# A change to a kernel

A Trainium2 kernel in raw Bass. Each change is traced through the code before it is run; then its result is given, and at the end why.

## The inputs

From the reference program:

~~~python
kernel_name = 'mk_conv_preact_d1_conv_nchw256_294fd3'
_drawn_inputs = setup_inputs
def setup_inputs(seed: int = 0):
    np.random.seed(seed)
    _w = jnp.asarray
    def _rec_inputs():
        import jax
        import jax.numpy as jnp
        _gk = jax.random.key(seed)
        x = -0.000125 + 0.9999 * jax.random.normal(jax.random.fold_in(_gk, 1), (32, 256, 64, 64), jnp.float32)
        return x
    x = _rec_inputs()
    def _L0_conv_setup():
        import jax, jax.numpy as jnp
        import numpy as np
        K = 3
        key = jax.random.key(seed)
        k1, k2 = jax.random.split(key)
        B, CIN, COUT, L = (32, 256, 256, 64)
        x = jax.random.normal(k1, (B, CIN, L, L), dtype=jnp.float32)
        rng = jnp.sqrt(jnp.asarray(1.0 / (CIN * K * K), dtype=jnp.float32))
        weight = (jax.random.uniform(k2, (COUT, CIN, K, K), dtype=jnp.float32) - 0.5) * 2.0 * rng
        return {'x': x, 'weight': weight}
    _L0_conv_all = _L0_conv_setup()
    _L0_conv_in = {k: v for k, v in _L0_conv_all.items() if k in ('weight', )}
    del _L0_conv_all
    return {
        "x": x,
        "L0_conv_weight": _L0_conv_in["weight"],
    }
def setup_inputs(seed=0):
    import zlib
    import numpy as np
    out = dict(_drawn_inputs(seed))
    spreads = {}
    factors = {}
    for name, (base, spread) in spreads.items():
        noise = np.random.default_rng([zlib.crc32(name.encode()), seed]).standard_normal(out[name].shape)
        drawn = base * np.exp(spread * noise) if base else spread * noise
        out[name] = jnp.asarray(drawn.astype(out[name].dtype))
    for name, factor in factors.items():
        out[name] = (out[name] * factor).astype(out[name].dtype)
    return out
~~~

## The kernel

This version passes the check below. Parts that the changes do not touch are left out, as marked.

~~~python
import concourse.bass as bass
from concourse import mybir
from contextlib import ExitStack
def groupnorm_conv3x3_residual(nc: bass.Bass, x: bass.AP, weight: bass.AP, out: bass.AP):
    f32, f16, i32 = mybir.dt.float32, mybir.dt.float16, mybir.dt.int32
    ALU = mybir.AluOpType
    ACT = mybir.ActivationFunctionType
    AX = mybir.AxisListType
    IMAGES, C, H, W = x.shape
    P = 128
    CH = C // P
    GROUP = C // 32
    HALF = H // 2
    TILES = HALF // 4
    CT = CH * TILES
    HW2 = W // 2
    NPIX = TILES * W
    NCOL = TILES * HW2
    PIECE = HALF * W
    KW = 3
    UCOL = KW * CH * C
    TAP = CH * C
    GN_EPS = 1e-5
    ROW_SCALE = 32.0
    TAP_SCALE = 2.0 ** 14
    TAP_PART = 24.0
    LAST = IMAGES - 1
    A, B, E0, E5 = range(4)
    PAIR_BANKS = (((0, 1), (2, 3)), ((4, 5), (0, 1)))
    END_BANKS = ((2, 3), (4, 5))
    x_v = x.rearrange("n (c p) (h r) w -> n h c p (r w)", p=P, h=2)
    out_v = out.rearrange("n (c p) (h r) w -> n h c p (r w)", p=P, h=2)
    w_v = weight.rearrange("(c p) i a b -> c p (i a b)", p=P)
    with ExitStack() as ctx:
        def sb(name, shape, dt):
            return ctx.enter_context(nc.sbuf_tensor(name, shape, dt))
        def sem(name):
            return ctx.enter_context(nc.semaphore(name))
# ... lines 39 to 44 left out
        u_hi = sb("u_hi", [P, 4, UCOL], f16)
        u_lo = sb("u_lo", [P, 4, UCOL], f16)
        ue_hi = sb("ue_hi", [P, 2, 4, TAP], f16)
        ue_lo = sb("ue_lo", [P, 2, 4, TAP], f16)
        first = sb("first", [P, CH, 2, NPIX], f32)
        extra = sb("extra", [P, 2, NPIX], f32)
        sumdiff = sb("sumdiff", [P, CH, TILES, 2, W], f32)
# ... lines 52 to 64 left out
        wpow = sb("wpow", [P, CH], f32)
        expmask = sb("expmask", [P, CH], i32)
        wrec = sb("wrec", [P, CH], f32)
        unsc = sb("unsc", [P, 7, CH], f32)
        UNSC = (-4.0, 4.0, 1.0, 2.0, -2.0, 6.0, -6.0)
        FROM_A, MINUS_A, FROM_B, TWICE_B, MINUS_TWICE_B, FROM_E, MINUS_E = range(7)
        wT = [v_hi[:, E0:E5 + 1, :].rearrange("p k n -> p (k n)").bitcast(f32)[:, 0:UCOL],
              sumdiff[:, :, :, :, :].rearrange("p c t b w -> p (c t b w)")[:, 0:UCOL],
              first[:, :, :, :].rearrange("p c b n -> p (c b n)")[:, 0:UCOL]]
# ... lines 74 to 78 left out
        tmix = wbuf[:, 0:4 * TAP].rearrange("p (l k n) -> p l k n", l=2, k=2)
        middle = wbuf[:, 2 * UCOL:2 * UCOL + 2 * TAP].rearrange("p (l n) -> p l n", l=2)
        prod = ctx.enter_context(nc.psum_tensor("prod", [P, 8, NPIX], f32))
# ... lines 82 to 94 left out
        tmixed = sem("tmixed")
# ... lines 96 to 99 left out
        u_added = [sem(f"u_added{k}") for k in range(2)]
        outer_added = [sem(f"outer_added{l}") for l in range(2)]
        inner_added = [sem(f"inner_added{l}") for l in range(2)]
# ... lines 103 to 124 left out
        lo_made = sem("lo_made")
        lo_added = [sem(f"lo_added{k}") for k in range(4)]
        first_done = sem("first_done")
        pair_done = sem("pair_done")
        first_ready = sem("first_ready")
        pair_read = sem("pair_read")
        rows_added = sem("rows_added")
        fours_added = sem("fours_added")
        inner_done = sem("inner_done")
        inner_kept = sem("inner_kept")
        end_done = sem("end_done")
        end_read = sem("end_read")
        kept_added = sem("kept_added")
        x_done = sem("x_done")
        def wait_all(eng, *needs):
            needs = [(s, n) for s, n in needs if not isinstance(n, int) or n > 0]
            for s, n in needs:
                if not isinstance(n, int):
                    eng.lower_val(n)
            for s, n in needs:
                eng.wait_ge(s, n)
        def fine_ready(u, k):
            if k == A:
                return (lo_made, CH) if isinstance(u, int) and u == 0 else (lo_added[A], 16 * u)
            return (lo_added[k], 16 * u + 16)
        def kept(c):
            return first[:, 0] if c == 0 else extra
        block = ctx.enter_context(nc.Block())
        @block.sync
        def _(sp):
            def load(i, par, h, c):
                sp.dma_start(xbuf[:, par, h, c, :], x_v[i, h, c]).then_inc(x_loaded[h][c], 16)
            def image(i, par, more):
                for h in range(2):
                    for c in range(CH):
                        sp.wait_ge(x_done, 4 * i + 2 * h + c + 1)
                        sp.dma_start(out_v[i, h, c], xbuf[:, par, h, c, :]).then_inc(stored[h][c], 16)
                    for c in range(CH if more else 0):
                        wait_all(sp, (stored[h][c], 16 * i + 16), (x_loaded[h][c], 16 * i + 32))
                        load(i + 2, par, h, c)
            for c in range(CH):
                sp.dma_start(wraw[c], w_v[c]).then_inc(w_loaded[c], 16)
            for c in range(CH):
                for h in range(2):
                    load(0, 0, h, c)
            for h in range(2):
                if h == 1:
                    for l in range(2):
                        sp.wait_ge(inner_added[l], 16)
                for c in range(CH):
                    sp.wait_ge(x_loaded[h][c], 16)
                    load(1, 1, h, c)
            with sp.Fori(0, IMAGES // 2 - 1) as two:
                image(2 * two, 0, True)
                image(2 * two + 1, 1, True)
            image(LAST - 1, 0, False)
            image(LAST, 1, False)
            for h in range(2):
                for c in range(CH):
                    sp.wait_ge(stored[h][c], 16 * IMAGES)
        @block.gpsimd
        def _(pool):
            pool.memset(ident[:, :], 0.0).then_inc(const_step, 1)
            pool.memset(zrow[:, :, :], 0.0)
            edges = diff[:, :, :, :, :].rearrange("p c t r w -> p (c t r) w")
            pool.memset(edges[:, :, 0:1], 0.0)
            pool.memset(edges[:, :, W + 1:W + 2], 0.0)
            pool.memset(sums[:, :], 0.0)
            pool.memset(squares[:, :], 0.0)
            pool.wait_ge(const_step, 1)
            pool.affine_select(out=ident[:, :], in_=ident[:, :], compare_op=ALU.not_equal, fill=1.0,
                               base=0, pattern=[[-1, P]], channel_multiplier=1).then_inc(const_ready, 1)
            def add_weights(n, dst, src, done):
                pool.wait_ge(u_minus, n)
                pool.dma_start(dst, src, accum_op=ALU.add).then_inc(done, 16)
            def add_item(n):
                pool.wait_ge(nhi_ready, n)
                pool.dma_start(v_lo[:, item_kind(n), :], item[:, n % 2, :],
                               accum_op=ALU.add).then_inc(lo_added[item_kind(n)], 16)
            for k in range(2):
                add_weights(k + 1, u_lo[:, 2 + k, :], fours[k], u_added[k])
            for l in range(2):
                add_weights(3 + l, ue_lo[:, l, 0:2, :],
                            wT[2 * l].rearrange("p (b n) -> p b n", b=KW)[:, 0:3:2, :], outer_added[l])
            add_item(1)
            add_item(2)
            for l in range(2):
                add_weights(5 + l, ue_lo[:, l, 2:4, :], tmix[:, l], inner_added[l])
            for n in range(3, 8 * IMAGES):
                pool.wait_ge(nhi_ready, n)
                pool.dma_start(v_lo[:, item_kind(n), :], item[:, n % 2, :],
                               accum_op=ALU.add).then_inc(lo_added[item_kind(n)], 16)
        @block.scalar
        def _(act):
            def add_up(i, par, h, c):
                before = 2 * c + h if isinstance(i, int) and i == 0 else 4 * i + 2 * h + c
                wait_all(act, (x_loaded[h][c], 16 * (i + 1)), (squares_ready, CH * i), (sums_ready, before))
                nc.scalar.activation(xbuf[:, par, h, c, :], xbuf[:, par, h, c, :], ACT.Copy,
                                     accum_out=sums[:, CH * h + c:CH * h + c + 1]).then_inc(sums_ready, 1)
            def square_up(i, par, c):
                wait_all(act, (negmean_ready, i + 1), (squares_ready, CH * i + c), (diff_ready, 2 * i))
                nc.scalar.activation(xn[:, :, 1:HALF + 1, :].rearrange("p c r w -> p c (r w)"),
                                     xbuf[:, par, :, c, :], ACT.Square, bias=negmean[:, c:c + 1],
                                     accum_out=squares[:, c:c + 1]).then_inc(squares_ready, 1)
            def root_up(i):
                act.wait_ge(variance_ready, i + 1)
                nc.scalar.activation(gn[:, 1, :], gn[:, 0, :], ACT.Sqrt).then_inc(root_ready, 1)
            def norm_edges(i, h):
                wait_all(act, (diff_ready, 2 * i + h), (gain_ready, i + 1 if h == 0 else 0))
                if h == 1:
                    nc.scalar.activation(xn[:, :, 0, :], xn[:, :, HALF, :], ACT.Copy).then_inc(edge_copied, 1)
                    act.wait_ge(edge_copied, i + 1)
                nc.scalar.activation(xn[:, :, 0 if h == 0 else HALF + 1, :], zrow[:, :, :], ACT.Copy)
            def norm_rows(i, par, h, c):
                ins = nc.scalar.activation(xn[:, c, 1:HALF + 1, :].rearrange("p r w -> p (r w)"),
                                           xbuf[:, par, h, c, :], ACT.Identity,
                                           bias=shift[:, c:c + 1], scale=gain[:, c:c + 1])
                if h == 0:
                    ins = nc.scalar.activation(xn[:, c, HALF + 1, :], xbuf[:, par, 1, c, 0:W], ACT.Identity,
                                               bias=shift[:, c:c + 1], scale=gain[:, c:c + 1])
                ins.then_inc(norm_ready, 1)
            def normalise(i, par, h):
                norm_edges(i, h)
                norm_rows(i, par, h, 0)
                norm_rows(i, par, h, 1)
            def minus_high(u, k):
                n = 4 * u + k
                free = (pair_done, 4 * u + 2 * k - 2) if k < E0 else (end_done, 4 * u)
                wait_all(act, (rows_ready, n + 1), free)
                nc.scalar.activation(v_lo[:, k, :], item[:, k % 2, :], ACT.Copy,
                                     scale=-1.0).then_inc(nhi_ready, 1)
            def high(u, k):
                nc.scalar.activation(v_hi[:, k, :], item[:, k % 2, :], ACT.Copy).then_inc(hi_ready, 1)
            def copy_first(u, k, c):
                bank = prod[:, PAIR_BANKS[k][c][0], :]
                slot = ((x_done, 2 * u - 1) if c == 0 else (pair_read, 4 * u)) if k == A else \
                    (pair_read, 4 * u + c + 1)
                wait_all(act, (first_done, 4 * u + 2 * k + c + 1), slot)
                ins = nc.scalar.activation(first[:, c, 0, :], bank, ACT.Copy,
                                           scale=unsc[:, FROM_A if k == A else FROM_B, c:c + 1])
                if k == B:
                    ins = nc.scalar.activation(first[:, c, 1, :], bank, ACT.Copy,
                                               scale=unsc[:, TWICE_B, c:c + 1])
                ins.then_inc(first_ready, 1)
            def keep_inner(u, c):
                b0 = END_BANKS[c][0]
                m = prod[:, b0:b0 + 2, :].rearrange("p j (s n) -> p j s n", s=2)
                f = kept(c)[:, :, :].rearrange("p j (s n) -> p j s n", s=2)
                wait_all(act, (inner_done, 2 * u + c + 1),
                         (pair_read, 4 * u + 3) if c == 0 else (x_done, 2 * u))
                nc.scalar.activation(f[:, :, 0, :], m[:, :, 1, :], ACT.Copy, scale=unsc[:, MINUS_E, c:c + 1])
                nc.scalar.activation(f[:, :, 1, :], m[:, :, 0, :], ACT.Copy,
                                     scale=unsc[:, FROM_E, c:c + 1]).then_inc(inner_kept, 1)
            def unit(i, par, h, last=False):
                u = 2 * i + h
                stats = not last
                ahead = not (last and h == 1)
                if h == 0 and stats:
                    add_up(i + 1, 1 - par, 0, 0)
                copy_first(u, A, 0)
                minus_high(u, E0)
                if h == 1 and stats:
                    root_up(i + 1)
                high(u, E0)
                if h == 0 and stats:
                    add_up(i + 1, 1 - par, 0, 1)
                copy_first(u, A, 1)
                minus_high(u, E5)
                if h == 1 and stats:
                    norm_edges(i + 1, 0)
                    norm_rows(i + 1, 1 - par, 0, 0)
                high(u, E5)
                if h == 1 and stats:
                    norm_rows(i + 1, 1 - par, 0, 1)
                if h == 0 and stats:
                    add_up(i + 1, 1 - par, 1, 0)
                copy_first(u, B, 0)
                if h == 0 and stats:
                    add_up(i + 1, 1 - par, 1, 1)
                if ahead:
                    minus_high(u + 1, A)
                    high(u + 1, A)
                copy_first(u, B, 1)
                keep_inner(u, 0)
                keep_inner(u, 1)
                if ahead:
                    minus_high(u + 1, B)
                    high(u + 1, B)
                if h == 0 and stats:
                    square_up(i + 1, 1 - par, 0)
                    square_up(i + 1, 1 - par, 1)
                if h == 1 and not last:
                    normalise(i + 1, 1 - par, 1)
            def unit_first():
                norm_edges(0, 1)
                norm_rows(0, 0, 1, 0)
                act.wait_ge(outer_added[1], 16)
                act.wait_ge(tmixed, 2)
                copy_first(0, A, 0)
                norm_rows(0, 0, 1, 1)
                act.wait_ge(u_added[0], 16)
                minus_high(0, E0)
                act.wait_ge(outer_added[0], 16)
                act.wait_ge(tmixed, 1)
                high(0, E0)
                for l in range(2):
                    act.wait_ge(tmixed, l + 1)
                    high_weights(ue_hi[:, l, 2:4, :], tmix[:, l], 1.0)
                    minus_weights(ue_lo[:, l, 2:4, :], tmix[:, l])
                copy_first(0, A, 1)
                minus_high(0, E5)
                high(0, E5)
                add_up(1, 1, 0, 0)
                copy_first(0, B, 0)
                minus_high(1, A)
                copy_first(0, B, 1)
                keep_inner(0, 0)
                high(1, A)
                keep_inner(0, 1)
                add_up(1, 1, 0, 1)
                add_up(1, 1, 1, 0)
                add_up(1, 1, 1, 1)
                minus_high(1, B)
                high(1, B)
                square_up(1, 1, 0)
                square_up(1, 1, 1)
            def image(i, par, last=False):
                if isinstance(i, int) and i == 0:
                    unit_first()
                else:
                    unit(i, par, 0, last)
                unit(i, par, 1, last)
            def minus_weights(dst, src):
                nc.scalar.activation(dst, src, ACT.Copy, scale=-1.0).then_inc(u_minus, 1)
            def high_weights(dst, src, factor):
                nc.scalar.activation(dst, src, ACT.Copy, scale=factor).then_inc(u_hi_ready, 1)
            act.wait_ge(const_ready, 1)
            nc.scalar.activation(extra[:, 0, 0:1], zrow[:, 0, 0:1], ACT.Sqrt).then_inc(table_ready, 1)
            act.wait_ge(table_ready, 1)
            act.wait_ge(wrec_ready, 1)
            nc.scalar.activation(wraw[0], wraw[0], ACT.Copy, scale=wrec[:, 0:1]).then_inc(w_scaled_act, 1)
            for c in range(CH):
                for h in range(2):
# ... lines 368 to 384 left out
            nc.scalar.activation(v_hi[:, A, part:2 * part], item[:, 0, part:2 * part],
                                 ACT.Copy).then_inc(hi_ready, 1)
            act.wait_ge(mixed, 6)
            high_weights(u_hi[:, 3, :], fours[1], 1.0)
            for k in range(2):
                minus_weights(u_lo[:, 2 + k, :], fours[k])
            outer_taps = [wT[2 * l].rearrange("p (b n) -> p b n", b=KW)[:, 0:3:2, :] for l in range(2)]
            for l in range(2):
                high_weights(ue_hi[:, l, 0:2, :], outer_taps[l], 1.0)
                minus_weights(ue_lo[:, l, 0:2, :], outer_taps[l])
            for l in range(2):
                nc.scalar.activation(middle[:, l, :], wT[2 * l][:, TAP:2 * TAP], ACT.Copy,
                                     scale=0.5).then_inc(middle_ready, 1)
            minus_high(0, B)
            high(0, B)
# ... lines 400 to 402 left out
            image(LAST, 1, last=True)
        @block.tensor
        def _(pe):
            def pair(u, k, c, first_unit=False):
                if first_unit and c == 0 and k == A:
                    pe.wait_ge(u_ready, 2)
                if first_unit and c == 0 and k == B:
                    for n in range(2):
                        pe.wait_ge(u_added[n], 16)
                halves = first_unit and k == A and c == 0
                if c == 0 and not halves:
                    wait_all(pe, (hi_ready, 4 * u + k + 1), fine_ready(u, k))
                if k == A:
                    free = (pair_read, 4 * u) if c == 0 else (end_read, 2 * u - 1)
                else:
                    free = (end_read, 2 * u) if c == 0 else (pair_read, 4 * u + 1)
                wait_all(pe, free)
                hi, lo = (v[:, k, :].rearrange("p (c t j w) -> p c t j w", c=CH, t=TILES, j=2)
                          for v in (v_hi, v_lo))
                for b in range(2):
                    bank = prod[:, PAIR_BANKS[k][c][b], :].rearrange("p (t w) -> p t w", w=W)
                    n = 0
                    taps = [(kw, ci) for kw in (1, 0, 2) for ci in range(CH)]
                    if halves:
                        taps = [(kw, ci) for ci in range(CH) for kw in (1, 0, 2)]
                    for kw, ci in taps:
                        if halves and b == 0 and kw == 1:
                            pe.wait_ge(lo_made, ci + 1)
                        o0, o1 = max(0, 1 - kw), W - max(0, kw - 1)
                        col = (kw * CH + ci) * C + c * P
                        for w, v in ((u_hi, hi), (u_hi, lo), (u_lo, hi)):
                            ins = nc.tensor.matmul(bank[:, :, o0:o1], w[:, 2 * k + b, col:col + P],
                                                   v[:, ci, :, b, o0 + kw - 1:o1 + kw - 1],
                                                   start=(n == 0), stop=(n == 3 * KW * CH - 1))
                            n += 1
                    ins.then_inc(first_done if b == 0 else pair_done, 1)
            def end_terms(l, c, q, half, opens, closes):
                hi, lo = (v[:, E0 + l, :].rearrange("p (q c n) -> p q c n", q=4, c=CH) for v in (v_hi, v_lo))
                bank = prod[:, END_BANKS[c][l], half * NCOL:(half + 1) * NCOL]
                n = 0
                for ci in range(CH):
                    col = ci * C + c * P
                    for w, v in ((ue_hi, hi), (ue_hi, lo), (ue_lo, hi)):
                        ins = nc.tensor.matmul(bank, w[:, l, q, col:col + P], v[:, q, ci, :],
                                               start=(opens and n == 0),
                                               stop=(closes and n == 3 * CH - 1), skip_group_check=True)
                        n += 1
                return ins
            def inner(u, first_unit=False):
                for c in range(CH):
                    wait_all(pe, (pair_read, 4 * u + 2 + c))
                    for l in range(2):
                        if c == 0:
                            wait_all(pe, (hi_ready, 4 * u + E0 + l + 1), fine_ready(u, E0 + l))
                            if first_unit:
                                pe.wait_ge(outer_added[l], 16)
                                pe.wait_ge(inner_added[l], 16)
                        end_terms(l, c, 2, 0, True, False)
                        ins = end_terms(l, c, 3, 1, False, False)
                    ins.then_inc(inner_done, 1)
            def outer(u):
                for c in range(CH):
                    pe.wait_ge(inner_kept, 2 * u + c + 1)
                    for l in range(2):
                        end_terms(l, c, 0, 0, False, True)
                        ins = end_terms(l, c, 1, 1, False, True)
                        ins.then_inc(end_done, 1)
            def unit(i, h, last=False, first=False):
                u = 2 * i + h
                first_unit = first and h == 0
                stats = not last
                pair(u, A, 0, first_unit)
                pair(u, A, 1)
                pair(u, B, 0, first_unit)
                pair(u, B, 1)
                inner(u, first_unit)
                outer(u)
            def image(i, last=False, first=False):
                unit(i, 0, last, first)
                unit(i, 1, last, first)
            pe.wait_ge(const_ready, 1)
            def turn(tap, c):
                for ci in range(CH):
# ... lines 486 to 504 left out
        def _(dve):
# ... lines 506 to 517 left out
            def centre(i):
                dve.wait_ge(sums_ready, 4 * (i + 1))
                group_total(sums[:, :], 8 * i, -1.0)
                nc.vector.tensor_tensor(negmean[:, :], total[:, 0:CH], total[:, CH:2 * CH],
                                        ALU.add).then_inc(negmean_ready, 1)
            GN_STEPS = 4
            def variance(i):
                wait_all(dve, (squares_ready, CH * (i + 1)), (norm_ready, 2 * CH * i))
                group_total(squares[:, :], 8 * i + 4, 1.0)
                nc.vector.tensor_scalar(gn[:, 0, :], total[:, 0:CH], GN_EPS, None,
                                        ALU.add).then_inc(variance_ready, 1)
            def make_gain(i):
                step = GN_STEPS * i
                var, root, y, t = (gn[:, n, :] for n in range(4))
                dve.wait_ge(root_ready, i + 1)
                nc.vector.reciprocal(y, root).then_inc(gn_step, 1)
                dve.wait_ge(gn_step, step + 1)
                nc.vector.tensor_tensor(t, var, y, ALU.mult).then_inc(gn_step, 1)
                dve.wait_ge(gn_step, step + 2)
                nc.vector.tensor_tensor(root, t, y, ALU.mult).then_inc(gn_step, 1)
                dve.wait_ge(gn_step, step + 3)
                nc.vector.tensor_scalar(t, root, -0.5 * ROW_SCALE, 1.5 * ROW_SCALE, ALU.mult,
                                        ALU.add).then_inc(gn_step, 1)
                dve.wait_ge(gn_step, step + 4)
                nc.vector.tensor_tensor(gain[:, :], t, y, ALU.mult).then_inc(gain_made, 1)
                dve.wait_ge(gain_made, i + 1)
                nc.vector.tensor_tensor(shift[:, :], negmean[:, :], gain[:, :],
                                        ALU.mult).then_inc(gain_ready, 1)
# ... lines 546 to 553 left out
            def rows_a(u):
                set_free(u, A)
                v = item[:, A % 2, :].rearrange("p (c t m) -> p c t m", c=CH, t=TILES)
                for c in range(CH):
                    wait_all(dve, (norm_ready, CH * u + c + 1))
                    tiles = xn[:, c, 1:1 + HALF, :].rearrange("p (t r) w -> p t (r w)", r=4)
                    lower, upper = tiles[:, :, 0:2 * W], tiles[:, :, 2 * W:4 * W]
                    ins = nc.vector.scalar_tensor_tensor(v[:, c], lower, -4.0, upper, ALU.mult, ALU.add)
                ins.then_inc(pq_ready, 1)
                pq = item[:, A % 2, :].rearrange("p (n j w) -> p n j w", j=2, w=W)
                dve.wait_ge(pq_ready, u)
                nc.vector.tensor_tensor(pq[:, :, 0, :], pq[:, :, 1, :], pq[:, :, 0, :],
                                        ALU.add).then_inc(sum_ready, 1)
                dve.wait_ge(sum_ready, u)
                nc.vector.scalar_tensor_tensor(pq[:, :, 1, :], pq[:, :, 1, :], 2.0, pq[:, :, 0, :], ALU.mult,
                                               ALU.subtract).then_inc(rows_ready, 1)
# ... lines 570 to 597 left out
            def rows_b(u):
                wait_all(dve, (rows_ready, 4 * u), (norm_ready, CH * u + CH))
                flat = diff[:, :, :, :, :].rearrange("p c t r w -> p c (t r) w")
                nc.vector.tensor_tensor(flat[:, :, :, 1:W + 1], xn[:, :, 2:HALF + 2, :], xn[:, :, 0:HALF, :],
                                        ALU.subtract).then_inc(diff_ready, 1)
                set_free(u, B)
                v = item[:, B % 2, :].rearrange("p (n j w) -> p n j w", j=2, w=W)
                d1, d2 = dif[:, :, 1, 1:W + 1], dif[:, :, 2, 1:W + 1]
                dve.wait_ge(diff_ready, u + 1)
                nc.vector.scalar_tensor_tensor(v[:, :, 0, :], d1, 2.0, d2, ALU.mult, ALU.add)
                nc.vector.scalar_tensor_tensor(v[:, :, 1, :], d1, -2.0, d2, ALU.mult,
                                               ALU.add).then_inc(rows_ready, 1)
            def rows_end(u, l):
                k, r = E0 + l, 3 * l
                wait_all(dve, (rows_ready, 4 * u + k))
                z = dif[:, :, r, :]
                nc.vector.scalar_tensor_tensor(z, dif[:, :, l, :], -4.0, dif[:, :, l + 2, :], ALU.mult,
                                               ALU.add).then_inc(end_row, 1)
                set_free(u, k)
                v = item[:, k % 2, :].rearrange("p (q n m) -> p q n m", q=4, m=HW2)
                planar = v[:, 0:2]
                left, right = (z[:, :, a:a + W].rearrange("p n (m s) -> p s n m", s=2) for a in (0, 2))
                mid = z[:, :, 1:W + 1].rearrange("p n (m s) -> p s n m", s=2)
                dve.wait_ge(end_row, 2 * u + l + 1)
                nc.vector.tensor_tensor(planar[:, 0], left[:, 0], right[:, 0], ALU.subtract)
                nc.vector.tensor_tensor(planar[:, 1], right[:, 1], left[:, 1], ALU.subtract)
                nc.vector.tensor_tensor(v[:, 2], mid[:, 0], mid[:, 1], ALU.add)
                nc.vector.tensor_tensor(v[:, 3], mid[:, 1], mid[:, 0], ALU.subtract).then_inc(rows_ready, 1)
            def gather_pair(u, k, c):
                m = prod[:, PAIR_BANKS[k][c][1], :].rearrange("p (t w) -> p t w", w=W)
                f = [first[:, c, b, :].rearrange("p (t w) -> p t w", w=W) for b in range(2)]
                pos, neg = (unsc[:, n, c:c + 1] for n in ((FROM_A, MINUS_A) if k == A else (FROM_B, MINUS_TWICE_B)))
                wait_all(dve, (first_ready, 4 * u + 2 * k + c + 1), (pair_done, 4 * u + 2 * k + c + 1),
                         (fours_added, u) if k == A else (rows_added, u + 1))
                nc.vector.scalar_tensor_tensor(sumdiff[:, c, :, 0, :], m, pos, f[0], ALU.mult, ALU.add)
                nc.vector.scalar_tensor_tensor(sumdiff[:, c, :, 1, :], m, neg, f[k],
                                               ALU.mult, ALU.add).then_inc(pair_read, 1)
            both = sumdiff[:, :, :, :, :].rearrange("p c t b w -> p (c t) (b w)")
            def row_pairs(par, h):
                return xbuf[:, par, h].rearrange("p c (t s m) -> p (c t) s m", s=2, m=2 * W)
            def add_a(u, par, h):
                xr = row_pairs(par, h)
                dve.wait_ge(pair_read, 4 * u + 2)
                nc.vector.tensor_tensor(xr, xr, both.unsqueeze(2).broadcast_to([P, CT, 2, 2 * W]),
                                        ALU.add).then_inc(rows_added, 1)
            def add_b(u, par, h):
                xr = row_pairs(par, h)
                dve.wait_ge(pair_read, 4 * u + 4)
                nc.vector.tensor_tensor(xr[:, :, 0, :], xr[:, :, 0, :], both, ALU.add)
                nc.vector.scalar_tensor_tensor(xr[:, :, 1, :], both, 4.0, xr[:, :, 1, :], ALU.mult,
                                               ALU.add).then_inc(fours_added, 1)
            def gather_ends(u, par, h):
                for c in range(CH):
                    b0 = END_BANKS[c][0]
                    wait_all(dve, (inner_kept, 2 * u + c + 1), (end_done, 4 * u + 2 * c + 2))
                    f = kept(c)[:, :, :].rearrange("p j n -> p (j n)")
                    nc.vector.scalar_tensor_tensor(f, prod[:, b0:b0 + 2, :].rearrange("p j n -> p (j n)"),
                                                   unsc[:, FROM_E, c:c + 1], f, ALU.mult,
                                                   ALU.add).then_inc(end_read, 1)
                    xe = xbuf[:, par, h, c, :].rearrange("p (t r m s) -> p r s t m", r=4, m=HW2, s=2)
                    f = kept(c)[:, :, :].rearrange("p j (s t m) -> p j s t m", s=2, m=HW2)
                    wait_all(dve, (end_read, 2 * u + c + 1), (fours_added, u + 1))
                    nc.vector.tensor_tensor(xe[:, 0], xe[:, 0], f[:, 0], ALU.add)
                    nc.vector.tensor_tensor(xe[:, 3], xe[:, 3], f[:, 1], ALU.add).then_inc(x_done, 1)
            def gather_last(u, par, h):
# ... lines 663 to 670 left out
                for c in range(CH):
                    for l in range(2):
                        m = prod[:, END_BANKS[c][l], :].rearrange("p (s t m) -> p s t m", s=2, m=HW2)
                        wait_all(dve, (kept_added, 2 * c + l + 1), (end_done, 4 * u + 2 * c + l + 1))
                        for s in range(2):
                            xs = rows(c)[:, 3 * l, s]
                            ins = nc.vector.scalar_tensor_tensor(xs, m[:, s], unsc[:, FROM_E, c:c + 1], xs, ALU.mult, ALU.add)
                    ins.then_inc(x_done, 1)
            def unit(i, par, h, last=False):
                u = 2 * i + h
                stats = not last
                ahead = not (last and h == 1)
                rows_end(u, 0)
                gather_pair(u, A, 0)
                if h == 1 and stats:
                    variance(i + 1)
                rows_end(u, 1)
                if h == 1 and stats:
                    make_gain(i + 1)
                gather_pair(u, A, 1)
                add_a(u, par, h)
                if ahead:
                    rows_a(u + 1)
                gather_pair(u, B, 0)
                if ahead:
                    rows_b(u + 1)
                gather_pair(u, B, 1)
                add_b(u, par, h)
                if h == 0 and stats:
                    centre(i + 1)
                if ahead:
                    gather_ends(u, par, h)
                else:
                    gather_last(u, par, h)
            def image(i, par, last=False):
                unit(i, par, 0, last)
                unit(i, par, 1, last)
# ... lines 708 to 772 left out
def item_kind(n):
    return n % 4
_INS = ['x', 'L0_conv_weight']
_OUTS = [((32, 256, 64, 64), 'float32')]
def kernel(**inputs):
# ... lines 778 to 783 left out
    for name in _INS:
        a = _np.ascontiguousarray(inputs[name])
        arrays[f"in_{name}_dram"] = a
        args.append(nc.dram_tensor(f"in_{name}_dram", a.shape, _mybir.dt.from_np(a.dtype), kind="ExternalInput").ap())
    for i, (shape, dtype) in enumerate(_OUTS):
        dt = _mybir.dt.from_np(_np.dtype(dtype))
        args.append(nc.dram_tensor(f"out_{i}_dram", shape, dt, kind="ExternalOutput").ap())
# ... lines 791 to 795 left out
~~~

## The check

Each version is built for the chip and then run in the instruction-level simulator with its race detector on. The run must end, and the outputs must be finite and agree with the reference within bounds. A version can fail by a data race, a semaphore race, a deadlock, NaN or inf, wrong values, a read of memory that it has not written, or a refusal by the build. The simulator fills memory that was never written with NaN and refuses most reads of bytes that still belong to an earlier tile.

## Change 1, to the kernel above

~~~diff
--- before.py
+++ after.py
@@ -26,8 +26,8 @@
     TAP_PART = 24.0
     LAST = IMAGES - 1
     A, B, E0, E5 = range(4)
-    PAIR_BANKS = (((0, 1), (2, 3)), ((4, 5), (0, 1)))
-    END_BANKS = ((2, 3), (4, 5))
+    PAIR_BANKS = ((0, 1), (2, 3))
+    END_BANKS = ((4, 5), (6, 7))
     x_v = x.rearrange("n (c p) (h r) w -> n h c p (r w)", p=P, h=2)
     out_v = out.rearrange("n (c p) (h r) w -> n h c p (r w)", p=P, h=2)
     w_v = weight.rearrange("(c p) i a b -> c p (i a b)", p=P)
@@ -65,9 +65,9 @@
         wpow = sb("wpow", [P, CH], f32)
         expmask = sb("expmask", [P, CH], i32)
         wrec = sb("wrec", [P, CH], f32)
-        unsc = sb("unsc", [P, 7, CH], f32)
-        UNSC = (-4.0, 4.0, 1.0, 2.0, -2.0, 6.0, -6.0)
-        FROM_A, MINUS_A, FROM_B, TWICE_B, MINUS_TWICE_B, FROM_E, MINUS_E = range(7)
+        unsc = sb("unsc", [P, 6, CH], f32)
+        UNSC = (-4.0, -8.0, 1.0, 4.0, 6.0, -6.0)
+        FROM_A, TWICE_A, FROM_B, FOUR_B, FROM_E, MINUS_E = range(6)
         wT = [v_hi[:, E0:E5 + 1, :].rearrange("p k n -> p (k n)").bitcast(f32)[:, 0:UCOL],
               sumdiff[:, :, :, :, :].rearrange("p c t b w -> p (c t b w)")[:, 0:UCOL],
               first[:, :, :, :].rearrange("p c b n -> p (c b n)")[:, 0:UCOL]]
@@ -127,6 +127,7 @@
         first_done = sem("first_done")
         pair_done = sem("pair_done")
         first_ready = sem("first_ready")
+        sum_copied = sem("sum_copied")
         pair_read = sem("pair_read")
         rows_added = sem("rows_added")
         fours_added = sem("fours_added")
@@ -148,7 +149,7 @@
                 return (lo_made, CH) if isinstance(u, int) and u == 0 else (lo_added[A], 16 * u)
             return (lo_added[k], 16 * u + 16)
         def kept(c):
-            return first[:, 0] if c == 0 else extra
+            return first[:, c]
         block = ctx.enter_context(nc.Block())
         @block.sync
         def _(sp):
@@ -208,9 +209,10 @@
                             wT[2 * l].rearrange("p (b n) -> p b n", b=KW)[:, 0:3:2, :], outer_added[l])
             add_item(1)
             add_item(2)
-            for l in range(2):
-                add_weights(5 + l, ue_lo[:, l, 2:4, :], tmix[:, l], inner_added[l])
-            for n in range(3, 8 * IMAGES):
+            add_weights(5, ue_lo[:, 0, 2:4, :], tmix[:, 0], inner_added[0])
+            add_item(3)
+            add_weights(6, ue_lo[:, 1, 2:4, :], tmix[:, 1], inner_added[1])
+            for n in range(4, 8 * IMAGES):
                 pool.wait_ge(nhi_ready, n)
                 pool.dma_start(v_lo[:, item_kind(n), :], item[:, n % 2, :],
                                accum_op=ALU.add).then_inc(lo_added[item_kind(n)], 16)
@@ -256,22 +258,21 @@
             def high(u, k):
                 nc.scalar.activation(v_hi[:, k, :], item[:, k % 2, :], ACT.Copy).then_inc(hi_ready, 1)
             def copy_first(u, k, c):
-                bank = prod[:, PAIR_BANKS[k][c][0], :]
-                slot = ((x_done, 2 * u - 1) if c == 0 else (pair_read, 4 * u)) if k == A else \
-                    (pair_read, 4 * u + c + 1)
-                wait_all(act, (first_done, 4 * u + 2 * k + c + 1), slot)
-                ins = nc.scalar.activation(first[:, c, 0, :], bank, ACT.Copy,
-                                           scale=unsc[:, FROM_A if k == A else FROM_B, c:c + 1])
-                if k == B:
-                    ins = nc.scalar.activation(first[:, c, 1, :], bank, ACT.Copy,
-                                               scale=unsc[:, TWICE_B, c:c + 1])
-                ins.then_inc(first_ready, 1)
+                n = 4 * u + 2 * k + c + 1
+                wait_all(act, (first_done, n), (pair_read, 2 * u + k))
+                nc.scalar.activation(extra[:, c, :], prod[:, PAIR_BANKS[k][c], :], ACT.Copy,
+                                     scale=unsc[:, TWICE_A if k == A else FOUR_B, c:c + 1]).then_inc(first_ready, 1)
+            def copy_sum(u, k, c):
+                wait_all(act, (pair_done, 4 * u + 2 * k + c + 1),
+                         (fours_added, u) if k == A else (rows_added, u + 1))
+                nc.scalar.activation(sumdiff[:, c, :, 0, :],
+                                     prod[:, PAIR_BANKS[k][c], :].rearrange("p (t w) -> p t w", w=W), ACT.Copy,
+                                     scale=unsc[:, FROM_A if k == A else FROM_B, c:c + 1]).then_inc(sum_copied, 1)
             def keep_inner(u, c):
                 b0 = END_BANKS[c][0]
                 m = prod[:, b0:b0 + 2, :].rearrange("p j (s n) -> p j s n", s=2)
                 f = kept(c)[:, :, :].rearrange("p j (s n) -> p j s n", s=2)
-                wait_all(act, (inner_done, 2 * u + c + 1),
-                         (pair_read, 4 * u + 3) if c == 0 else (x_done, 2 * u))
+                wait_all(act, (inner_done, 2 * u + c + 1), (x_done, 2 * u + c - 1))
                 nc.scalar.activation(f[:, :, 0, :], m[:, :, 1, :], ACT.Copy, scale=unsc[:, MINUS_E, c:c + 1])
                 nc.scalar.activation(f[:, :, 1, :], m[:, :, 0, :], ACT.Copy,
                                      scale=unsc[:, FROM_E, c:c + 1]).then_inc(inner_kept, 1)
@@ -279,75 +280,79 @@
                 u = 2 * i + h
                 stats = not last
                 ahead = not (last and h == 1)
+                copy_first(u, A, 0)
+                minus_high(u, E0)
+                high(u, E0)
+                copy_first(u, A, 1)
+                minus_high(u, E5)
+                high(u, E5)
+                copy_sum(u, A, 0)
                 if h == 0 and stats:
                     add_up(i + 1, 1 - par, 0, 0)
-                copy_first(u, A, 0)
-                minus_high(u, E0)
+                if h == 1 and stats:
+                    square_up(i + 1, 1 - par, 1)
+                copy_sum(u, A, 1)
+                if h == 0 and stats:
+                    add_up(i + 1, 1 - par, 0, 1)
                 if h == 1 and stats:
                     root_up(i + 1)
-                high(u, E0)
-                if h == 0 and stats:
-                    add_up(i + 1, 1 - par, 0, 1)
-                copy_first(u, A, 1)
-                minus_high(u, E5)
-                if h == 1 and stats:
                     norm_edges(i + 1, 0)
                     norm_rows(i + 1, 1 - par, 0, 0)
-                high(u, E5)
+                copy_first(u, B, 0)
+                if h == 0 and stats:
+                    add_up(i + 1, 1 - par, 1, 0)
                 if h == 1 and stats:
                     norm_rows(i + 1, 1 - par, 0, 1)
-                if h == 0 and stats:
-                    add_up(i + 1, 1 - par, 1, 0)
-                copy_first(u, B, 0)
+                copy_first(u, B, 1)
                 if h == 0 and stats:
                     add_up(i + 1, 1 - par, 1, 1)
                 if ahead:
                     minus_high(u + 1, A)
+                copy_sum(u, B, 0)
+                if ahead:
                     high(u + 1, A)
-                copy_first(u, B, 1)
+                copy_sum(u, B, 1)
                 keep_inner(u, 0)
                 keep_inner(u, 1)
+                if h == 0 and stats:
+                    square_up(i + 1, 1 - par, 0)
                 if ahead:
                     minus_high(u + 1, B)
                     high(u + 1, B)
-                if h == 0 and stats:
-                    square_up(i + 1, 1 - par, 0)
-                    square_up(i + 1, 1 - par, 1)
                 if h == 1 and not last:
                     normalise(i + 1, 1 - par, 1)
             def unit_first():
                 norm_edges(0, 1)
                 norm_rows(0, 0, 1, 0)
-                act.wait_ge(outer_added[1], 16)
-                act.wait_ge(tmixed, 2)
-                copy_first(0, A, 0)
+                act.wait_ge(u_added[1], 16)
+                copy_sum(0, A, 0)
                 norm_rows(0, 0, 1, 1)
+                copy_sum(0, A, 1)
                 act.wait_ge(u_added[0], 16)
                 minus_high(0, E0)
                 act.wait_ge(outer_added[0], 16)
                 act.wait_ge(tmixed, 1)
                 high(0, E0)
-                for l in range(2):
-                    act.wait_ge(tmixed, l + 1)
-                    high_weights(ue_hi[:, l, 2:4, :], tmix[:, l], 1.0)
-                    minus_weights(ue_lo[:, l, 2:4, :], tmix[:, l])
-                copy_first(0, A, 1)
+                inner_weights(0)
+                copy_first(0, B, 0)
                 minus_high(0, E5)
                 high(0, E5)
-                add_up(1, 1, 0, 0)
-                copy_first(0, B, 0)
+                copy_first(0, B, 1)
+                inner_weights(1)
+                copy_sum(0, B, 0)
                 minus_high(1, A)
-                copy_first(0, B, 1)
+                copy_sum(0, B, 1)
+                act.wait_ge(outer_added[1], 16)
                 keep_inner(0, 0)
                 high(1, A)
                 keep_inner(0, 1)
+                add_up(1, 1, 0, 0)
                 add_up(1, 1, 0, 1)
                 add_up(1, 1, 1, 0)
                 add_up(1, 1, 1, 1)
                 minus_high(1, B)
                 high(1, B)
                 square_up(1, 1, 0)
-                square_up(1, 1, 1)
             def image(i, par, last=False):
                 if isinstance(i, int) and i == 0:
                     unit_first()
@@ -358,6 +363,10 @@
                 nc.scalar.activation(dst, src, ACT.Copy, scale=-1.0).then_inc(u_minus, 1)
             def high_weights(dst, src, factor):
                 nc.scalar.activation(dst, src, ACT.Copy, scale=factor).then_inc(u_hi_ready, 1)
+            def inner_weights(l):
+                act.wait_ge(tmixed, l + 1)
+                high_weights(ue_hi[:, l, 2:4, :], tmix[:, l], 1.0)
+                minus_weights(ue_lo[:, l, 2:4, :], tmix[:, l])
             act.wait_ge(const_ready, 1)
             nc.scalar.activation(extra[:, 0, 0:1], zrow[:, 0, 0:1], ACT.Sqrt).then_inc(table_ready, 1)
             act.wait_ge(table_ready, 1)
@@ -388,10 +397,12 @@
             high_weights(u_hi[:, 3, :], fours[1], 1.0)
             for k in range(2):
                 minus_weights(u_lo[:, 2 + k, :], fours[k])
+            copy_first(0, A, 0)
             outer_taps = [wT[2 * l].rearrange("p (b n) -> p b n", b=KW)[:, 0:3:2, :] for l in range(2)]
             for l in range(2):
                 high_weights(ue_hi[:, l, 0:2, :], outer_taps[l], 1.0)
                 minus_weights(ue_lo[:, l, 0:2, :], outer_taps[l])
+            copy_first(0, A, 1)
             for l in range(2):
                 nc.scalar.activation(middle[:, l, :], wT[2 * l][:, TAP:2 * TAP], ACT.Copy,
                                      scale=0.5).then_inc(middle_ready, 1)
@@ -403,39 +414,42 @@
             image(LAST, 1, last=True)
         @block.tensor
         def _(pe):
-            def pair(u, k, c, first_unit=False):
-                if first_unit and c == 0 and k == A:
+            def pair(u, k, first_unit=False):
+                if first_unit and k == A:
                     pe.wait_ge(u_ready, 2)
-                if first_unit and c == 0 and k == B:
+                elif first_unit:
                     for n in range(2):
                         pe.wait_ge(u_added[n], 16)
-                halves = first_unit and k == A and c == 0
-                if c == 0 and not halves:
+                if not (first_unit and k == A):
                     wait_all(pe, (hi_ready, 4 * u + k + 1), fine_ready(u, k))
-                if k == A:
-                    free = (pair_read, 4 * u) if c == 0 else (end_read, 2 * u - 1)
-                else:
-                    free = (end_read, 2 * u) if c == 0 else (pair_read, 4 * u + 1)
-                wait_all(pe, free)
                 hi, lo = (v[:, k, :].rearrange("p (c t j w) -> p c t j w", c=CH, t=TILES, j=2)
                           for v in (v_hi, v_lo))
                 for b in range(2):
-                    bank = prod[:, PAIR_BANKS[k][c][b], :].rearrange("p (t w) -> p t w", w=W)
-                    n = 0
-                    taps = [(kw, ci) for kw in (1, 0, 2) for ci in range(CH)]
-                    if halves:
-                        taps = [(kw, ci) for ci in range(CH) for kw in (1, 0, 2)]
-                    for kw, ci in taps:
-                        if halves and b == 0 and kw == 1:
-                            pe.wait_ge(lo_made, ci + 1)
-                        o0, o1 = max(0, 1 - kw), W - max(0, kw - 1)
-                        col = (kw * CH + ci) * C + c * P
-                        for w, v in ((u_hi, hi), (u_hi, lo), (u_lo, hi)):
-                            ins = nc.tensor.matmul(bank[:, :, o0:o1], w[:, 2 * k + b, col:col + P],
-                                                   v[:, ci, :, b, o0 + kw - 1:o1 + kw - 1],
-                                                   start=(n == 0), stop=(n == 3 * KW * CH - 1))
-                            n += 1
-                    ins.then_inc(first_done if b == 0 else pair_done, 1)
+                    for c in range(CH):
+                        halves = first_unit and k == A and b == 0 and c == 0
+                        bank = prod[:, PAIR_BANKS[k][c], :].rearrange("p (t w) -> p t w", w=W)
+                        done = 4 * u + 2 * k + c
+                        if b == 0:
+                            wait_all(pe, (sum_copied, done - 3))
+                        else:
+                            wait_all(pe, (first_ready, done + 1))
+                        n = 0
+                        taps = [(kw, ci) for kw in (1, 0, 2) for ci in range(CH)]
+                        if halves:
+                            taps = [(kw, ci) for ci in range(CH) for kw in (1, 0, 2)]
+                        for kw, ci in taps:
+                            if halves and kw == 1:
+                                pe.wait_ge(lo_made, ci + 1)
+                            o0, o1 = max(0, 1 - kw), W - max(0, kw - 1)
+                            col = (kw * CH + ci) * C + c * P
+                            for w, v in ((u_hi, hi), (u_hi, lo), (u_lo, hi)):
+                                ins = nc.tensor.matmul(bank[:, :, o0:o1], w[:, 2 * k + b, col:col + P],
+                                                       v[:, ci, :, b, o0 + kw - 1:o1 + kw - 1],
+                                                       start=(b == 0 and n == 0),
+                                                       stop=(b == 1 and n == 3 * KW * CH - 1),
+                                                       skip_group_check=True)
+                                n += 1
+                        ins.then_inc(first_done if b == 0 else pair_done, 1)
             def end_terms(l, c, q, half, opens, closes):
                 hi, lo = (v[:, E0 + l, :].rearrange("p (q c n) -> p q c n", q=4, c=CH) for v in (v_hi, v_lo))
                 bank = prod[:, END_BANKS[c][l], half * NCOL:(half + 1) * NCOL]
@@ -450,7 +464,7 @@
                 return ins
             def inner(u, first_unit=False):
                 for c in range(CH):
-                    wait_all(pe, (pair_read, 4 * u + 2 + c))
+                    wait_all(pe, (end_read, 2 * u + c - 1))
                     for l in range(2):
                         if c == 0:
                             wait_all(pe, (hi_ready, 4 * u + E0 + l + 1), fine_ready(u, E0 + l))
@@ -471,10 +485,8 @@
                 u = 2 * i + h
                 first_unit = first and h == 0
                 stats = not last
-                pair(u, A, 0, first_unit)
-                pair(u, A, 1)
-                pair(u, B, 0, first_unit)
-                pair(u, B, 1)
+                pair(u, A, first_unit)
+                pair(u, B, first_unit)
                 inner(u, first_unit)
                 outer(u)
             def image(i, last=False, first=False):
@@ -623,26 +635,24 @@
                 nc.vector.tensor_tensor(planar[:, 1], right[:, 1], left[:, 1], ALU.subtract)
                 nc.vector.tensor_tensor(v[:, 2], mid[:, 0], mid[:, 1], ALU.add)
                 nc.vector.tensor_tensor(v[:, 3], mid[:, 1], mid[:, 0], ALU.subtract).then_inc(rows_ready, 1)
-            def gather_pair(u, k, c):
-                m = prod[:, PAIR_BANKS[k][c][1], :].rearrange("p (t w) -> p t w", w=W)
-                f = [first[:, c, b, :].rearrange("p (t w) -> p t w", w=W) for b in range(2)]
-                pos, neg = (unsc[:, n, c:c + 1] for n in ((FROM_A, MINUS_A) if k == A else (FROM_B, MINUS_TWICE_B)))
-                wait_all(dve, (first_ready, 4 * u + 2 * k + c + 1), (pair_done, 4 * u + 2 * k + c + 1),
-                         (fours_added, u) if k == A else (rows_added, u + 1))
-                nc.vector.scalar_tensor_tensor(sumdiff[:, c, :, 0, :], m, pos, f[0], ALU.mult, ALU.add)
-                nc.vector.scalar_tensor_tensor(sumdiff[:, c, :, 1, :], m, neg, f[k],
+            def gather_pair(u, k):
+                n = 4 * u + 2 * k + 2
+                total_of, difference = (sumdiff[:, :, :, b, :].rearrange("p c t w -> p (c t) w") for b in range(2))
+                doubled = extra[:, :, :].rearrange("p c (t w) -> p (c t) w", w=W)
+                wait_all(dve, (first_ready, n), (sum_copied, n), (fours_added, u) if k == A else (rows_added, u + 1))
+                nc.vector.scalar_tensor_tensor(difference, total_of, -1.0 if k == A else -2.0, doubled,
                                                ALU.mult, ALU.add).then_inc(pair_read, 1)
             both = sumdiff[:, :, :, :, :].rearrange("p c t b w -> p (c t) (b w)")
             def row_pairs(par, h):
                 return xbuf[:, par, h].rearrange("p c (t s m) -> p (c t) s m", s=2, m=2 * W)
             def add_a(u, par, h):
                 xr = row_pairs(par, h)
-                dve.wait_ge(pair_read, 4 * u + 2)
+                dve.wait_ge(pair_read, 2 * u + 1)
                 nc.vector.tensor_tensor(xr, xr, both.unsqueeze(2).broadcast_to([P, CT, 2, 2 * W]),
                                         ALU.add).then_inc(rows_added, 1)
             def add_b(u, par, h):
                 xr = row_pairs(par, h)
-                dve.wait_ge(pair_read, 4 * u + 4)
+                dve.wait_ge(pair_read, 2 * u + 2)
                 nc.vector.tensor_tensor(xr[:, :, 0, :], xr[:, :, 0, :], both, ALU.add)
                 nc.vector.scalar_tensor_tensor(xr[:, :, 1, :], both, 4.0, xr[:, :, 1, :], ALU.mult,
                                                ALU.add).then_inc(fours_added, 1)
@@ -681,23 +691,19 @@
                 stats = not last
                 ahead = not (last and h == 1)
                 rows_end(u, 0)
-                gather_pair(u, A, 0)
+                rows_end(u, 1)
+                gather_pair(u, A)
                 if h == 1 and stats:
                     variance(i + 1)
-                rows_end(u, 1)
-                if h == 1 and stats:
                     make_gain(i + 1)
-                gather_pair(u, A, 1)
                 add_a(u, par, h)
                 if ahead:
                     rows_a(u + 1)
-                gather_pair(u, B, 0)
-                if ahead:
                     rows_b(u + 1)
-                gather_pair(u, B, 1)
-                add_b(u, par, h)
+                gather_pair(u, B)
                 if h == 0 and stats:
                     centre(i + 1)
+                add_b(u, par, h)
                 if ahead:
                     gather_ends(u, par, h)
                 else:
~~~

### Trace

1. Hunks in order.
 - Pair banks become 0,1 (A) and 2,3 (B); end banks 4..7.
 - `unsc` shrinks to 6 columns with new factors.
 - Semaphore `sum_copied` is new.
 - `kept(c)` becomes `first[:, c]`.
 - Pool: item 3 goes between the two inner weight DMAs.
 - ACT: `copy_first` writes `extra[:, c, :]`; new `copy_sum` writes the sum half of `sumdiff`; `keep_inner` waits change; `unit`, `unit_first` and setup are reordered; `inner_weights` is factored out.
 - PE: `pair` loops b outside c, and b=1 accumulates on b=0; `inner` waits on `end_read`.
 - DVE: one `gather_pair` per k, `pair_read` counts 2 per unit, `centre` moves before `add_b`, `rows_end(u, 1)` before the gather.

2. Arithmetic. Let P0, P1 be the two products. Old A: sum -4P0-4P1, difference -4P0+4P1. New A: the sum is FROM_A(P0+P1); the difference is -1·sum + (-8P0) = -4P0+4P1. Old B: P0+P1 and 2P0-2P1. New B: -2(P0+P1)+4P0 = 2P0-2P1. Both match.

3. PSUM accumulation. `start=(b == 0 and n == 0)` falls on kw=1, where o0=0 and o1=64, so the first matmul covers all 512 columns and sets every bit. The narrower taps and all of b=1 add. Each bank holds one open group, so no other start clears its bits. The Trainium skill's PSUM page permits a synchronised read in mid-group; `copy_first` does that after `first_done`.

4. Bank hand-over. b=1 waits `first_ready` at 4u+2k+c+1, the number `copy_first` produces in the order A0, A1, B0, B1. b=0 waits `sum_copied` at 4u+2k+c-3 = 4(u-1)+2k+c+1, the preceding reader of that same bank. At u=0 the wait drops out; at u=1, k=A, c=0 it is 1; at u=63, k=B, c=1 it is 252. `inner` waits `end_read` 2u+c-1 = 2(u-1)+c+1, the last reader of that c's end banks. No ACT or DVE read overlaps a PE write.

5. `extra`. `copy_first(u, k, ·)` waits `pair_read` 2u+k, exactly the gathers before it. `gather_pair` waits `first_ready` n=4u+2k+2, covering both c. `extra` is [P, 2, 512], and its view merges to [P, 16, 64], like the two `sumdiff` halves. Operands are SBUF on DVE and PSUM to SBUF on ACT, all fp32: legal.

6. `sumdiff`. The sum half is written after `fours_added` u for A (reader `add_b(u-1)`) and after `rows_added` u+1 for B (reader `add_a(u)`). The gather waits `sum_copied`, and the adds wait `pair_read` 2u+1 and 2u+2. Each reader is closed by a completion count.

7. `first`. `keep_inner(u, c)` waits `x_done` 2u+c-1 = 2(u-1)+c+1, which follows the last read of `first[:, c]` in `gather_ends`. It is also `wT[2]`: before `keep_inner(0, 0)` come `outer_added[1]` and `tmixed` 2 (inside `inner_weights(1)`). Closed.

8. Does the first `copy_sum` overwrite `wT[1]` too early? It waits `u_added[1]` and `pair_done` 1, behind `u_ready` 2 and `mixed` 6. Whether `fours` lives there is left out, but both DMA and mixing reads that are visible lie behind these waits. `wT[0]` still has `outer_added[0]` and `tmixed` 1 before `high(0, E0)`, and `u_added[0]` still precedes `minus_high(0, E0)`.

9. Setup order: can `copy_first(0, A, 0)` stall? It needs `first_done` 1, so `u_ready` 2 and `lo_made` 2. The printed second half of `v_hi[:, A]` precedes it. If DVE awaited `middle_ready` before making `lo_made`, there would be a cycle; that DVE setup is left out, as is the place that fills `unsc`. No printed line shows either problem.

10. First unit. ACT: `copy_sum` A0 and A1, `minus_high` E0, `high`, `inner_weights(0)`, `copy_first(0, B, 0)` awaiting `pair_read` 1. DVE does `rows_end` 0 and 1, whose item slots were used by A and B, then the gather; nothing there needs the later ACT work. PE B needs `lo_added[B]` from item 1, and pool reaches it after minus counts 1..4, all earlier on ACT. Pool then meets item 2, minus 5, item 3, minus 6, which is exactly ACT's order. `copy_sum(0, B, 0)` needs `add_a(0)`; `minus_high(1, A)` needs `rows_a(1)`, whose norms were issued. `centre(1)` needs sums 8, issued after `keep_inner(0, 1)`; that needs only PE `inner`, with `end_read` 0. The chain moves.

11. Middle unit u=2i+1. ACT issues `copy_sum(A, 0)`, `square_up(i+1, ·, 1)`, `copy_sum(A, 1)`, then `root_up`. DVE gathers at `sum_copied` 4u+2, then variance finds both squares. Gain lets ACT normalise. `copy_first(B)` needs only the A gather. `rows_a` and `rows_b` of u+1 come before the B gather and need norms already issued and E-kind highs already issued. `copy_sum(B)` needs `add_a`, which DVE runs after gain. No wait points backwards into a later ACT item. In the even unit, four `add_up` calls precede `keep_inner`, so `centre` cannot block it.

12. Does the moved `square_up(·, 1)` trample `xn`? Its scratch is the interior of both channel halves. It waits `diff_ready` 2(i+1), after `rows_b(2i+1)`, and DVE has run `rows_a(2i+1)` before that. `norm_edges(i+1, 0)` comes later on ACT. Its `squares_ready` wait 2(i+1)+1 is fed by the even unit, and the next image's `add_up` wait 2(i+2) by this one. `negmean` is next rewritten one image later, after `make_gain` read it.

13. v buffers. `minus_high(u+1, A)` waits `pair_done` 4u+2, both c of A in the new order; B waits 4u+4; E kinds wait `end_done` 4u. `hi_ready` and `nhi_ready` still rise A, B, E0, E5.

14. Last unit: no stats and no ahead. `copy_sum` and `keep_inner` still run, so `sum_copied` ends at 256, and the PE waits stay inside it. `gather_last` is partly left out; its printed waits on `end_done` fit banks 4..7.

15. Forecast: nothing printed breaks. The riskiest new access is PE adding b=1 to a bank ACT is still reading, closed by `wait_all(pe, (first_ready, done + 1))`. What doubt remains sits in the unseen setup order of step 9.

Verdict before the run: it passes the check (chance of passing: 80 in 100).

### Result

The version passed the check. It also gave the right result on a Trainium2 chip.

## Why change 1 passed

A near version failed with a data race:

~~~text
PsumBankConflict: PSUM bank conflict (core 0): DVE READ(prod) and the earlier Activation READ(prod) both use PSUM bank 0, partitions 0-31, and nothing orders them: the earlier instruction is Activation instruction #36 and engine DVE is only synchronized with Activation instructions through #32.
Prior Instruction I-838 : ACT Activation wait:S[pair_done]>=1 out=[dt.float32@sumdiff_set:[[2048, 128], [128, 8], [1, 64]]] in=[dt.float32@prod_set:[[4096, 128], [1, 512]], 0, dt.float32@unsc_set:[[16, 128], [1, 1]], 0] func=ActivationFunctionType.Copy  update:S[sum_copied]++1
[cut]
~~~

From that version to this one (the hunks that bear on the fault; 5 others are left out):

~~~diff
--- before.py
+++ after.py
@@ -431,5 +431,5 @@
                         done = 4 * u + 2 * k + c
                         if b == 0:
-                            wait_all(pe, (pair_read, done - 3), (sum_copied, done - 3))
+                            wait_all(pe, (sum_copied, done - 3))
                         else:
                             wait_all(pe, (first_ready, done + 1))
@@ -636,11 +636,10 @@
                 nc.vector.tensor_tensor(v[:, 2], mid[:, 0], mid[:, 1], ALU.add)
                 nc.vector.tensor_tensor(v[:, 3], mid[:, 1], mid[:, 0], ALU.subtract).then_inc(rows_ready, 1)
-            def gather_pair(u, k, c):
-                n = 4 * u + 2 * k + c + 1
-                m = prod[:, PAIR_BANKS[k][c], :].rearrange("p (t w) -> p t w", w=W)
-                neg = unsc[:, MINUS_A if k == A else MINUS_TWICE_B, c:c + 1]
-                wait_all(dve, (first_ready, n), (pair_done, n), (fours_added, u) if k == A else (rows_added, u + 1))
-                nc.vector.scalar_tensor_tensor(sumdiff[:, c, :, 1, :], m, neg,
-                                               extra[:, c, :].rearrange("p (t w) -> p t w", w=W),
+            def gather_pair(u, k):
+                n = 4 * u + 2 * k + 2
+                total_of, difference = (sumdiff[:, :, :, b, :].rearrange("p c t w -> p (c t) w") for b in range(2))
+                doubled = extra[:, :, :].rearrange("p c (t w) -> p (c t) w", w=W)
+                wait_all(dve, (first_ready, n), (sum_copied, n), (fours_added, u) if k == A else (rows_added, u + 1))
+                nc.vector.scalar_tensor_tensor(difference, total_of, -1.0 if k == A else -2.0, doubled,
                                                ALU.mult, ALU.add).then_inc(pair_read, 1)
             both = sumdiff[:, :, :, :, :].rearrange("p c t b w -> p (c t) (b w)")
~~~

The easiest place to break was the pair bank, which change 1 gives two ACT readers: `copy_first` in mid-group and `copy_sum` at the end. `gather_pair` now reads only SBUF: `total_of` from `sumdiff` and `doubled` from `extra`. It waits `(first_ready, n), (sum_copied, n)` with n = 4u+2k+2, so both ACT copies of both channel halves are complete.

The near version's gather read `prod[:, PAIR_BANKS[k][c], :]` itself, waiting `first_ready` n and `pair_done` n with its own n = 4u+2k+c+1. `copy_sum` of the same bank waits `pair_done` n too, so one increment released both reads and neither read waited for the other; the gather's `first_ready` wait covers only `copy_first`. The message shows the ACT side: `S[pair_done]>=1`, output to `sumdiff`, `S[sum_copied]++1`, which is `copy_sum(0, A, 0)`, instruction #36. DVE was synchronised only through #32. The message does not print the DVE instruction; likely it is `gather_pair(0, A, 0)`.

The deciding rule is in the message and on the Trainium skill's PSUM page: two engines may not use one bank and quadrant at once, reads against reads included. The near version on a chip: not run.

With no DVE reader left in the pair banks, `wait_all(pe, (sum_copied, done - 3))` alone frees a bank for PE. The first reader is covered by `(first_ready, done + 1)` before b=1.

The trace in hindsight. The forecast was right. Steps 5 and 6 decided it: the gather's operands are in SBUF and it waits `sum_copied`. Neither step names the ACT and DVE read conflict on a pair bank; step 4 closes only PE writes against readers.

Step 11 is false in "`copy_first(B)` needs only the A gather": it also waits `first_done`, 4u+3 for c=0 and 4u+4 for c=1.

Steps 8 and 9 left the place of `fours`, the DVE setup and the filling of `unsc` open, and step 14 rested partly on `gather_last`. The pass shows that the setup order does not hang and that the results are right; it does not show those lines.

To carry over. When a change makes two engines use the same PSUM bank after one PE increment, check that one engine waits for the other's completion, even if both only read. A shared wait on the producer orders neither reader against the other.
